# A change to a kernel

A Trainium2 kernel in raw Bass. Each change is traced through the code before it is run; then its result is given, and at the end why.

## The inputs

From the reference program:

~~~python
kernel_name = 'mk_xattn_ffn_d1_seqx_r8_4426e5'
~~~

The reference program's inputs, by name, type and shape:

~~~text
x: float32 [64, 128, 128]
ctx_1024: float32 [64, 120, 128]
mask_BxS2_bf0: bool [64, 120]
L0_xattn_Wq: float32 [128, 128]
L0_xattn_bq: float32 [128]
L0_xattn_Wk: float32 [128, 128]
L0_xattn_bk: float32 [128]
L0_xattn_Wv: float32 [128, 128]
L0_xattn_bv: float32 [128]
L0_xattn_Wo: float32 [128, 128]
L0_xattn_bo: float32 [128]
L0_ffn_Wr: float32 [8, 128]
L0_ffn_W1: float32 [8, 128, 512]
L0_ffn_b1: float32 [8, 512]
L0_ffn_W2: float32 [8, 512, 128]
L0_ffn_b2: float32 [8, 128]
~~~

## The kernel

This version passes the check below. Parts that the changes do not touch are left out, as marked.

~~~python
from contextlib import ExitStack
import concourse.bass as bass
from concourse import mybir
F32 = mybir.dt.float32
F32R = mybir.dt.float32r
U32 = mybir.dt.uint32
I32 = mybir.dt.int32
BF16 = mybir.dt.bfloat16
ALU = mybir.AluOpType
ACT = mybir.ActivationFunctionType
AX = mybir.AxisListType
P = 128
MASKED = -float(2**100)
EPS = 1e-5
# ... lines 15 to 24 left out
def moe_attention(nc, x, ctx, mask, maskT, Wq, Wk, bqk, Wv, bv, Wo, bo, Wr, W1, b12, W2, out):
    S, B, D = x.shape
    KL = ctx.shape[2]
    E, _, HID = W1.shape
    H, DH = 16, 8
    G, J = 4, 4
    R = 32
    NHI, NLO, MSK = 3, 7, 11
    NCH = B // 2
# ... lines 34 to 38 left out
    REGION = NTOK + TB
    SPARE = E * REGION
# ... lines 41 to 47 stand in the diff
    K2 = 2 * KL
    NK = N2 + K2
    NP = 6
    ND = 4
    NC = 3
    with ExitStack() as st:
        sb = lambda name, shape, dt=F32: st.enter_context(nc.sbuf_tensor(name, shape, dt))
        sem = lambda name: st.enter_context(nc.semaphore(name))
        two = lambda name: [sem(f"{name}{k}") for k in range(2)]
        four = lambda name: [sem(f"{name}{k}") for k in range(4)]
        xres = sb("xres", [P, B, D])
        x2s = sb("x2s", [P, N2])
        xn = [sb(f"xn{k}", [P, 2, D]) for k in range(2)]
        rows = [sb(f"rows{k}", [P, 2, 2, ROW]) for k in range(4)]
# ... lines 62 to 64 left out
        dense = [sb(f"dense{k}", [P, G, NK], F32R) for k in range(ND)]
# ... lines 66 to 71 left out
        mx = [sb(f"mx{k}", [P, J, G, 2]) for k in range(2)]
# ... lines 73 to 75 left out
        on = sb("on", [P, H, DH])
# ... lines 77 to 87 left out
        ident = sb("ident", [P, P])
        wrT = sb("wrT", [P, E])
        stats = sb("stats", [P, 4, 6])
        mv = sb("mv", [P, 4, 2])
# ... lines 92 to 100 stand in the diff
        tsum = sb("tsum", [P, 2])
        tinv = sb("tinv", [P, 2])
        tidx = sb("tidx", [P, 2, 8], U32)
        pick = sb("pick", [P, 4])
        hot = sb("hot", [P, 2, 2, E], BF16)
        taken = sb("taken", [P, 2, E], BF16)
        taken2 = sb("taken2", [P, E], BF16)
        before = sb("before", [P, E], BF16)
# ... lines 109 to 111 left out
        eidx = sb("eidx", [P, E])
# ... lines 113 to 117 left out
        idf = sb("idf", [P, 4])
# ... lines 119 to 142 left out
        wsp = sb("wsp", [P, 2, 2, HID], F32R)
        hid = sb("hid", [P, 2, HID])
# ... lines 145 to 160 left out
        bank = [st.enter_context(nc.psum_tensor(f"bank{k}", [P, 512], F32)) for k in range(8)]
# ... lines 162 to 164 left out
        narrow = bank[5]
        small = bank[6:8]
        ysum = (bank[5], bank[7])
        rl_at, pos_at = slice(S, S + 2 * E), slice(S + 2 * E, S + 4 * E)
        w_in, w_in2, wqk_in, bias_in = (sem(k) for k in ("w_in", "w_in2", "wqk_in", "bias_in"))
        dense_set, kb_zero, qb_zero, pad_set = sem("dense_set"), sem("kb_zero"), sem("qb_zero"), sem("pad_set")
        x_in, ctx_in = four("x_in"), [sem(f"ctx_in{k}") for k in range(NC)]
# ... lines 172 to 190 stand in the diff
        zrow_done, spare_done, b_in = sem("zrow_done"), sem("spare_done"), sem("b_in")
        wraw_in, wsplit, wsave = two("wraw_in"), sem("wsplit"), two("wsave")
        cnt_full, tables, tails, tail_done, early_full, led = (
            sem(k) for k in ("cnt_full", "tables", "tails", "tail_done", "early_full", "led"))
        x_tile, w1_tile, w2_tile, b_tile, y_out = four("x_tile"), four("w1_tile"), four("w2_tile"), four("b_tile"), four("y_out")
        xt_full, xt_hi, xt_lo, id_done = (sem(k) for k in ("xt_full", "xt_hi", "xt_lo", "id_done"))
        h_full, h_hi, h_val, h_lo = sem("h_full"), sem("h_hi"), sem("h_val"), sem("h_lo")
        yt_full, yt_taken, yr_full, yr_taken = sem("yt_full"), sem("yt_taken"), sem("yr_full"), sem("yr_taken")
        y_in, fin_a, fin_b = [sem(f"y_in{k}") for k in range(4)], sem("fin_a"), sem("fin_b")
# ... lines 200 to 204 left out
        SLOTS = range(-4, NCH + 4)
        XGROUPS = [(0, 1), (1, 2), (2, 4)] + [(a, a + 4) for a in range(4, NCH, 4)]
        XGROUP = {c: i for i, (a, b) in enumerate(XGROUPS) for c in range(a, b)}
        WUNITS = {2 * u: u for u in range(2 * E)}
        def chunk(c):
            return 0 <= c < NCH
# ... lines 211 to 229 left out
        def _(sp):
            def load_x(i):
                a, b = XGROUPS[i]
# ... lines 233 to 239 stand in the diff
                else:
                    sp.wait_ge(b_full, 8 * (c - ND + 1))
                sp.wait_ge(hi_done, 2 * c + 1)
# ... lines 243 to 248 stand in the diff
                sp.dma_start(d[1::4, :, :].bitcast(F32), comp[:, NK:2 * NK].bitcast(F32)).then_inc(dn_in[c % 2], 16)
            def key_blocks(c):
                if c < 2:
                    sp.wait_ge(kb_zero, c + 1)
                else:
                    sp.wait_ge(w_full, 8 * (c - 1))
# ... lines 255 to 263 stand in the diff
                if c < 2:
                    sp.wait_ge(qb_zero, c + 1)
                else:
                    sp.wait_ge(b_full, 8 * (c - 1))
                for j in range(J):
                    sp.dma_start(qb[c % 2][R * j:R * j + R, j, :, :].bitcast(F32),
                                 dense[c % ND][R * j:R * j + R, :, 0:N2].bitcast(F32)).then_inc(qblk[c % 2], 16)
            def maxima(c):
                sp.wait_ge(nm_split, 2 * c + 2)
                sp.wait_ge(qblk[c % 2], 64 * (c // 2 + 1))
                for half, row in ((0, NHI), (1, NLO)):
                    sp.dma_start(qb[c % 2][row:row + 1].rearrange("a j g (b q) -> a (j g b) q", b=2).bitcast(F32),
                                 negm[c % 2][:, half, :].bitcast(F32)).then_inc(mrow[c % 2], 16)
# ... lines 277 to 286 left out
            sp.dma_start(bob[:, :], bo.rearrange("(a n) -> a n", a=1).to_broadcast([P, D])).then_inc(w_in2, 16)
            sp.wait_ge(mask_f, 1)
            sp.dma_start(maskd.bitcast(F32), maskf[:, :].bitcast(F32)).then_inc(mask_dram, 16)
# ... lines 290 to 299 stand in the diff
                if n == -2:
                    sp.dma_start(wrT[:, :], Wr).then_inc(w_in, 16)
# ... lines 302 to 311 left out
                if n + 1 in WUNITS:
                    u = WUNITS[n + 1]
                    if u >= 2:
# ... lines 315 to 330 stand in the diff
                sp.wait_ge(wsave[w], 16 * E)
            sp.wait_ge(b_in, 16)
# ... lines 333 to 341 left out
            def step(t, n):
# ... lines 343 to 350 left out
                def routed_to(last):
                    for k in range(4):
                        sp.wait_ge(scat[k], 64 * ((last - k) // 4 + 1))
                if n == -1:
                    start = [t + d for d in range(1, 5)]
                    sp.wait_ge(led, 1)
                    first(start[0])
                    routed_to(NCH - 1 - EARLY)
                    load_rows(start[0])
                    second(start[0])
                    first(start[1])
                    second(start[1])
                    routed_to(NCH - 3)
                    load_rows(start[1])
                    sp.wait_ge(b_full, 8 * NCH)
# ... lines 366 to 417 left out
        def _(pool):
# ... lines 419 to 424 left out
            def pads(k):
                g.tensor_copy(dense[k][:, :, 0:N2], ident[:, MSK:MSK + 1].rearrange("p (g a) -> p g a", g=1).to_broadcast([P, G, N2])).then_inc(dense_set, 1)
                g.tensor_copy(dense[k][:, :, N2:NK], ones_k[:, :].rearrange("p (g a) -> p g a", g=1).to_broadcast([P, G, K2])).then_inc(dense_set, 1)
# ... lines 428 to 450 left out
            def add_bias(c):
                pool.wait_ge(lnx_done, c + 1)
                for b in range(2):
                    xb = xres[:, 2 * c + b:2 * c + b + 1, :]
                    last = g.tensor_tensor(xb, xb, bob[:, :].rearrange("p (a d) -> p a d", a=1), ALU.add)
                last.then_inc(xbo_done, 1)
            def scatter(r, parts):
                if 0 in parts:
                    pool.wait_ge(pos_done, r + 1)
                for bk in parts:
                    g.indirect_dma_start(xd, bass.IndirectOffsetOnAxis(ap=posi[r % 4][:, bk:bk + 1], axis=0),
                                         rows[r % 4][:, bk // 2, bk % 2, :], None,
                                         bounds_check=SPARE - 1, oob_is_err=False).then_inc(scat[r % 4], 16)
# ... lines 464 to 516 stand in the diff
                f = t + d
# ... lines 518 to 521 left out
                g.tensor_copy(idt[f.phase][:, :], xrow[f.phase][:, :, D:D + 1].bitcast(I32).rearrange("p n a -> p (n a)")).then_inc(id_done, 1)
# ... lines 523 to 537 left out
        def _(dve):
# ... lines 539 to 549 left out
            def normalise(w):
                src = small[0][:, :].rearrange("p (h r) -> p h r", h=H)
                dve.wait_ge(ott_full, w + 1)
                v.reciprocal(rden[:].rearrange("p g j -> p (g j)"), src[:, :, DH]).then_inc(rc_done, 1)
                dve.wait_ge(rc_done, w + 1)
                dve.wait_ge(ont_full, w)
                v.tensor_tensor(on[:], src[:, :, 0:DH],
                                rden[:].rearrange("p g (j a) -> p (g j) a", a=1).to_broadcast([P, H, DH]),
                                ALU.mult).then_inc(on_done, 1)
            def residual(w):
                dve.wait_ge(wo_full, w + 1)
                dve.wait_ge(xbo_done, w // 2 + 1)
                xb = xres[:, w:w + 1, :].rearrange("p a d -> p (a d)")
                v.tensor_tensor(xb, small[1][:, 0:D], xb, ALU.add).then_inc(x1_done, 1)
            def low(c):
                dve.wait_ge(hi_done, 2 * c + 2)
                for i, (at, to) in enumerate(((slice(0, N2), 0), (slice(N2, NK), NK + N2))):
                    hi = comp[:, NK:NK + N2] if i == 0 else comp[:, N2:NK]
                    v.scalar_tensor_tensor(comp[:, to:to + at.stop - at.start], narrow[:, at], bias_qk[:, i:i + 1], hi,
                                           ALU.add, ALU.subtract).then_inc(lo_done, 1)
            def best(c, u):
                if not chunk(c):
                    return
                b, gg = divmod(u, G)
                m = 8 * c + u
                dve.wait_ge(w_full, m + 1)
                if u == 0:
                    dve.wait_ge(nm_full, max(c - 1, 0))
                v.tensor_reduce(mx[c % 2][:, :, gg, b], wide[m % 2][:, 0:J * KL].rearrange("p (j k) -> p j k", j=J),
# ... lines 579 to 585 stand in the diff
            def todo(n):
                out = []
                if chunk(n + 4):
                    out += [(b, xres[:, 2 * (n + 4) + b:2 * (n + 4) + b + 1, :]) for b in range(2)]
                if chunk(n - 2):
                    out += [(2 + b, xres[:, 2 * (n - 2) + b:2 * (n - 2) + b + 1, :]) for b in range(2)]
                return out
            def moments(n):
# ... lines 594 to 596 left out
                if chunk(n + 4):
                    k = XGROUP[n + 4]
# ... lines 599 to 604 stand in the diff
            def gather(n):
                i = n + 4
                if not todo(n):
# ... lines 608 to 667 stand in the diff
                if k == 0:
                    dve.wait_ge(pos_full, r + 1)
                    v.tensor_tensor(place[:], narrow[:, pos_at].rearrange("p (b e) -> p b e", b=2),
                                    region[:].rearrange("p (a e) -> p a e", a=1).to_broadcast([P, 2, E]), ALU.add).then_inc(pos_taken, 1)
                    if r == NCH - EARLY:
                        dve.wait_ge(early_full, 1)
                    v.tensor_tensor(before[:, :], before[:, :], taken2[:, :], ALU.add).then_inc(pos_chain, 1)
                elif k == 1:
                    dve.wait_ge(pos_taken, r + 1)
                    for b in range(2):
                        last = v.tensor_tensor(placed[:, 2 * b:2 * b + 2, :], hot[:, b, :, :],
# ... lines 679 to 688 left out
            def choose(r):
                dve.wait_ge(rl_full, r + 1)
                lg = narrow[:, rl_at].rearrange("p (b e) -> p b e", b=2)
                for b in range(2):
                    last = v.max(top[:, b, :], lg[:, b, :])
                last.then_inc(top_max, 1)
                dve.wait_ge(top_max, r + 1)
                for b in range(2):
                    last = v.max_index(tidx[:, b, :], top[:, b, :], lg[:, b, :])
                last.then_inc(rl_taken, 1)
                v.tensor_tensor(topd[:], top[:], top[:, :, 0:1].to_broadcast([P, 2, E]), ALU.subtract).then_inc(top_sub, 1)
            def early_lead():
# ... lines 701 to 706 left out
                v.scalar_tensor_tensor(tab_r[:, 0:HEAD], lead[:, 0:1].to_broadcast([1, HEAD]), float(REGION), lead_ofs[:, :],
                                       ALU.mult, ALU.add).then_inc(led, 1)
                link(v.tensor_scalar(lead_at[:, 0:E], eidx[0:1, :], lead[:, 0:1], None, ALU.is_equal))
                put(v.tensor_scalar(lead_row[:, :], lead_at[:, 0:1], float(HEAD * TB), None, ALU.mult))
# ... lines 711 to 755 stand in the diff
            put(v.memset(mv[:], 1.0))
# ... lines 757 to 771 left out
            def output_bias():
                dve.wait_ge(w_in2, 32)
                dve.wait_ge(bo_done, 1)
                v.tensor_tensor(bob[:, :], heads[:, 0:D], bob[:, :], ALU.add).then_inc(bo_done, 1)
# ... lines 776 to 841 left out
        def _(act):
# ... lines 843 to 849 left out
            def exponential(c, t):
                if not chunk(c):
                    return
                i = 8 * c + t
                act.wait_ge(b_full, i + 1)
                if i >= NP:
                    act.wait_ge(pv_done, (i - NP) // 4 + 1)
                if i == 0:
                    act.wait_ge(mcol_done, 1)
                a.activation(pt[i % NP][:].rearrange("p j q -> p (j q)"), scores[t % 2][0:KL, :], ACT.Exp,
                             bias=mcol[:, 2 * c + t // G:2 * c + t // G + 1], scale=SCALE).then_inc(exp_done, 1)
# ... lines 861 to 879 left out
            def take_heads(w):
                act.wait_ge(pv_done, w + 1)
                if w >= 2:
                    act.wait_ge(ott_full, w - 1)
                a.activation(ots[w % 2][:].rearrange("p g q -> p (g q)"), heads[:, :], ACT.Copy).then_inc(ot_taken, 1)
            def take_on(w):
                act.wait_ge(ont_full, w + 1)
                if w:
                    act.wait_ge(wo_full, w)
# ... lines 889 to 895 stand in the diff
                    last = a.activation(xn[f % 2][:, b, :], xres[:, 2 * f + b, :], ACT.Identity,
                                        bias=shift[:, b:b + 1], scale=ys[1][:, b:b + 1])
# ... lines 898 to 904 stand in the diff
                    last = a.activation(rows[r % 4][:, b, 0, 0:D], xres[:, 2 * r + b, :], ACT.Identity,
                                        bias=shift[:, 2 + b:3 + b], scale=ys[1][:, 2 + b:3 + b])
                last.then_inc(ln2_done, 1)
# ... lines 908 to 946 stand in the diff
                if after(n, d, 2):
                    act.wait_ge(h_full, f.count(HC, -HC))
                a.activation(xTh[f.parity], bank[4][:, :], ACT.Copy).then_inc(xt_hi, 1)
# ... lines 950 to 976 left out
        def _(pe):
            t_ = nc.tensor
            pe.wait_ge(ident_done, 2)
            def output_bias():
                pe.wait_ge(w_in, 2 * 16)
# ... lines 982 to 991 stand in the diff
            def project(c):
                pe.wait_ge(hx_done, c + 1)
                if c == 0:
# ... lines 995 to 1004 stand in the diff
                pe.wait_ge(ctx_in[p % NC], 16 * (p // NC + 1))
                t_.matmul(narrow[:, 0:N2], wraw[:, 0, :], xT[c % 2][:, :], start=True, stop=True)
# ... lines 1007 to 1049 stand in the diff
                    pe.wait_ge(w_free, m - 1)
                t_.matmul(wide[m % 2][:, 0:J * KL].rearrange("p (j k) -> p j k", j=J), dense[c % ND][:, g, b * S:(b + 1) * S],
                          kb[c % 2][:, :, g, b * KL:(b + 1) * KL], start=True, stop=True).then_inc(w_full, 1)
            def by_key(c, t):
# ... lines 1054 to 1063 left out
            def weigh(w):
                c, b = divmod(w, 2)
                pe.wait_ge(exp_done, 4 * w + 4)
                if w == 0:
                    pe.wait_ge(bo_done, 2)
                else:
                    pe.wait_ge(ot_taken, w)
                if b == 0:
                    pe.wait_ge(v_taken, c + 1)
                for g in range(G):
                    for j in range(J):
                        last = t_.matmul(heads[R * j:R * j + R, g * S:(g + 1) * S], vs[c % 2][:, b, G * g + j, :],
                                         pt[(4 * w + g) % NP][:, j, :], start=True, stop=True, tile_position=(0, R * j))
# ... lines 1077 to 1099 stand in the diff
                    last = t_.matmul(narrow[:, rl_at.start + b * E:rl_at.start + (b + 1) * E], x2s[:, b * S:(b + 1) * S],
# ... lines 1101 to 1110 stand in the diff
                    last = t_.matmul(dst, ones[:, :], before[:, :], start=False, stop=b == 0)
                    if b:
                        last = t_.matmul(dst, ones[:, :], taken[:, 0, :], start=False, stop=True)
# ... lines 1114 to 1169 stand in the diff
                if not (n == -1 and d == 1):
                    pe.wait_ge(xt_lo, f.count(1))
# ... lines 1172 to 1176 left out
            pe.wait_ge(pos_chain, 3 * NCH - 2)
            pe.wait_ge(x2t_taken, NCH)
# ... lines 1179 to 1220 left out
def laid_out(inputs):
    import numpy as np
    a = {name: np.asarray(value) for name, value in inputs.items()}
    E, HID, D = a['L0_ffn_W2'].shape
# ... lines 1225 to 1239 left out
def kernel(**inputs):
# ... lines 1241 to 1250 left out
    B, S, D = inputs["x"].shape
# ... lines 1252 to 1255 left out
~~~

## The check

Each version is built for the chip and then run in the instruction-level simulator with its race detector on. The run must end, and the outputs must be finite and agree with the reference within bounds. A version can fail by a data race, a semaphore race, a deadlock, NaN or inf, wrong values, a read of memory that it has not written, or a refusal by the build. The simulator fills memory that was never written with NaN and refuses most reads of bytes that still belong to an earlier tile.

## Change 1, to the kernel above

~~~diff
--- before.py
+++ after.py
@@ -41,7 +41,7 @@
     ROW = D + 4
     NOWHERE = 1 << 20
     HEAD = 3
-    EARLY = 3
+    EARLY = 4
     NQ = B // TN
     SCALE = float(DH) ** -0.5
     N2 = 2 * S
@@ -92,9 +92,9 @@
         ve = sb("ve", [P, 4])
         minus_half = sb("minus_half", [P, 4])
         ys = [sb(f"y{k}", [P, 4]) for k in range(2)]
-        yy = sb("yy", [P, 4])
+        yy = [sb(f"yy{k}", [P, 4]) for k in range(3)]
+        neg = sb("neg", [P, 4])
         shift = sb("shift", [P, 4])
-        vyy = sb("vyy", [P, 4])
         top = sb("top", [P, 2, 8])
         topd = sb("topd", [P, 2, 8])
         tope = sb("tope", [P, 2, 8])
@@ -172,19 +172,20 @@
         mask_in, mask_f, mask_dram, mcol_done = sem("mask_in"), sem("mask_f"), sem("mask_dram"), sem("mcol_done")
         mask_row = two("mask_row")
         ident_done, bo_done, half_done, vs_zero = sem("ident_done"), sem("bo_done"), sem("half_done"), sem("vs_zero")
-        st_done, ag_done, ve_done, root_done, nt_done, lnx_done, ln2_done, dve_chain = (
-            sem(k) for k in ("st_done", "ag_done", "ve_done", "root_done", "nt_done", "lnx_done", "ln2_done", "dve_chain"))
+        st_done, ag_done, ln_chain, nt_done, lnx_done, ln2_done, dve_chain = (
+            sem(k) for k in ("st_done", "ag_done", "ln_chain", "nt_done", "lnx_done", "ln2_done", "dve_chain"))
         tx_full, hx_done, pj_full, hi_done, lo_done, xbo_done = (
             sem(k) for k in ("tx_full", "hx_done", "pj_full", "hi_done", "lo_done", "xbo_done"))
         w_full, w_free = sem("w_full"), sem("w_free")
-        dn_in, qblk, kblk, mrow = two("dn_in"), two("qblk"), two("kblk"), two("mrow")
+        dn_in, qblk, kblk, kfirst, mrow = two("dn_in"), two("qblk"), two("kblk"), two("kfirst"), two("mrow")
         v_full, v_taken = sem("v_full"), sem("v_taken")
         nm_full, nm_split = sem("nm_full"), sem("nm_split")
         b_full, exp_done, pv_done = sem("b_full"), sem("exp_done"), sem("pv_done")
         ot_taken, ott_full, rc_done, on_done = sem("ot_taken"), sem("ott_full"), sem("rc_done"), sem("on_done")
         ont_full, ont_taken, wo_full, x1_done = sem("ont_full"), sem("ont_taken"), sem("wo_full"), sem("x1_done")
         x2t_full, x2t_taken, rl_full, rl_taken = sem("x2t_full"), sem("x2t_taken"), sem("rl_full"), sem("rl_taken")
-        top_max, top_sub, top_exp, top_chain, routed = (sem(k) for k in ("top_max", "top_sub", "top_exp", "top_chain", "routed"))
+        top_max, top_sub, top_exp, pick_chain, share_chain, routed = (
+            sem(k) for k in ("top_max", "top_sub", "top_exp", "pick_chain", "share_chain", "routed"))
         pos_full, pos_taken, pos_chain, pos_done, kept = (
             sem(k) for k in ("pos_full", "pos_taken", "pos_chain", "pos_done", "kept"))
         scat, rows2 = four("scat"), sem("rows2")
@@ -233,7 +234,7 @@
                 sp.dma_start(xres[:, 2 * a:2 * b, :], x[:, 2 * a:2 * b, :]).then_inc(x_in[i % 4], 16)
             def load_ctx(p):
                 sp.dma_start(ctxr[p % NC][:, :, :], ctx[:, 4 * p:4 * p + 4, :].rearrange("d (c b) k -> d c (b k)", c=2)).then_inc(ctx_in[p % NC], 16)
-            def spread(c):
+            def spread_high(c):
                 d = dense[c % ND][:]
                 if c < ND:
                     sp.wait_ge(dense_set, 2 * (c + 1))
@@ -243,6 +244,8 @@
                 sp.dma_start(d[2::4, :, 0:N2].bitcast(F32), comp[:, NK:NK + N2].bitcast(F32)).then_inc(dn_in[c % 2], 16)
                 sp.wait_ge(hi_done, 2 * c + 2)
                 sp.dma_start(d[2::4, :, N2:NK].bitcast(F32), comp[:, N2:NK].bitcast(F32)).then_inc(dn_in[c % 2], 16)
+            def spread_low(c):
+                d = dense[c % ND][:]
                 sp.wait_ge(lo_done, 2 * c + 1)
                 sp.dma_start(d[0::4, :, :].bitcast(F32), comp[:, 0:NK].bitcast(F32)).then_inc(dn_in[c % 2], 16)
                 sp.wait_ge(lo_done, 2 * c + 2)
@@ -255,9 +258,11 @@
                 sp.wait_ge(dn_in[c % 2], 64 * (c // 2 + 1))
                 for j in range(J):
                     sp.dma_start(kb[c % 2][R * j:R * j + R, j, :, :].bitcast(F32),
-                                 dense[c % ND][R * j:R * j + R, :, N2:NK].bitcast(F32)).then_inc(kblk[c % 2], 16)
+                                 dense[c % ND][R * j:R * j + R, :, N2:NK].bitcast(F32)).then_inc((kblk if j else kfirst)[c % 2], 16)
             def mask_rows(c):
-                sp.wait_ge(kblk[c % 2], 64 * (c // 2 + 1))
+                if c == 0:
+                    sp.wait_ge(mask_dram, 16)
+                sp.wait_ge(kfirst[c % 2], 16 * (c // 2 + 1))
                 sp.dma_start(kb[c % 2][MSK:MSK + 1].rearrange("a j g n -> a (j g) n").bitcast(F32),
                              maskd.bitcast(F32)[2 * c:2 * c + 2, :].rearrange("(a g b) k -> a g (b k)", a=1, g=1).to_broadcast([1, G * J, K2])).then_inc(mask_row[c % 2], 16)
             def query_blocks(c):
@@ -290,10 +295,6 @@
             def slot(n):
                 if chunk(n + 1):
                     query_blocks(n + 1)
-                if n == -2:
-                    sp.wait_ge(mask_dram, 16)
-                if chunk(n + 2):
-                    mask_rows(n + 2)
                 if n == -3:
                     load_x(3)
                     load_ctx(1)
@@ -315,16 +316,19 @@
                         sp.wait_ge(wsplit, 2 * u - 2)
                     sp.dma_start(hid[:, u % 2, :], (W1, W2)[u % 2][u // 2]).then_inc(wraw_in[u % 2], 16)
                 if chunk(n + 3):
-                    spread(n + 3)
+                    spread_high(n + 3)
+                if chunk(n + 1):
+                    maxima(n + 1)
+                if chunk(n + 3):
+                    spread_low(n + 3)
                 if n - 1 in WUNITS:
                     u = WUNITS[n - 1]
                     sp.wait_ge(wsplit, 2 * u + 2)
                     sp.dma_start(wd[u // 2].rearrange("p (k w n) -> p k w n", k=2, w=2)[:, :, u % 2, :].bitcast(F32),
                                  wsp[:, :, u % 2, :].bitcast(F32)).then_inc(wsave[u % 2], 16)
-                if chunk(n + 1):
-                    maxima(n + 1)
                 if chunk(n + 3):
                     key_blocks(n + 3)
+                    mask_rows(n + 3)
             for n in SLOTS:
                 slot(n)
             for w in range(2):
@@ -464,53 +468,67 @@
             def root(n):
                 i = n + 4
                 pool.wait_ge(ag_done, i + 1)
-                if i:
-                    pool.wait_ge(nt_done, 4 * i)
-                g.tensor_scalar(ve[:, :], mv[:, :, 1], 1.0, EPS, ALU.mult, ALU.add).then_inc(ve_done, 1)
-                pool.wait_ge(ve_done, i + 1)
-                g.tensor_tensor(ys[0][:, :], ve[:, :], minus_half[:, :], ALU.pow).then_inc(root_done, 1)
+                g.tensor_scalar(ve[:, :], mv[:, :, 1], 1.0, EPS, ALU.mult, ALU.add).then_inc(ln_chain, 1)
+                pool.wait_ge(ln_chain, 6 * i + 1)
+                g.tensor_tensor(ys[0][:, :], ve[:, :], minus_half[:, :], ALU.pow).then_inc(ln_chain, 1)
+                pool.wait_ge(ln_chain, 6 * i + 2)
+                g.tensor_tensor(yy[0][:, :], ve[:, :], ys[0][:, :], ALU.mult).then_inc(ln_chain, 1)
+                pool.wait_ge(ln_chain, 6 * i + 3)
+                g.tensor_tensor(yy[1][:, :], yy[0][:, :], ys[0][:, :], ALU.mult).then_inc(ln_chain, 1)
+                pool.wait_ge(ln_chain, 6 * i + 4)
+                g.tensor_scalar(yy[2][:, :], yy[1][:, :], 0.5, -1.5, ALU.mult, ALU.add).then_inc(ln_chain, 1)
+                pool.wait_ge(ln_chain, 6 * i + 5)
+                g.tensor_tensor(neg[:, :], yy[2][:, :], ys[0][:, :], ALU.mult).then_inc(ln_chain, 1)
+                pool.wait_ge(ln_chain, 6 * i + 6)
+                if chunk(n + 3):
+                    pool.wait_ge(lnx_done, n + 4)
+                if chunk(n - 3):
+                    pool.wait_ge(ln2_done, n - 2)
+                g.tensor_scalar(ys[1][:, :], neg[:, :], -1.0, 0.0, ALU.mult, ALU.add)
+                g.tensor_tensor(shift[:, :], mv[:, :, 0], neg[:, :], ALU.mult).then_inc(nt_done, 1)
             pool.wait_ge(half_done, 1)
             pool.wait_ge(pad_set, 1)
             pads(0)
+            def copy_rows(r):
+                pool.wait_ge(ln2_done, r + 1)
+                rw = rows[r % 4]
+                g.tensor_scalar(rw[:, :, 1, 0:D], rw[:, :, 0, 0:D], 1.0, 0.0, ALU.mult, ALU.add).then_inc(rows2, 1)
+                g.tensor_scalar(rw[:, :, :, D:D + 1].bitcast(I32).rearrange("p b k a -> p (b k a)"), idf[:, :], 1.0, 0.0, ALU.mult, ALU.add).then_inc(rows2, 1)
+                pool.wait_ge(rows2, 3 * r + 2)
+                g.tensor_scalar(idf[:, :], idf[:, :], 1.0, 4.0, ALU.mult, ALU.add).then_inc(rows2, 1)
+                pool.wait_ge(rows2, 3 * r + 3)
+            def split_weights(u):
+                e, w = divmod(u, 2)
+                pool.wait_ge(wraw_in[w], 16 * (e + 1))
+                if e >= 1:
+                    pool.wait_ge(wsave[w], 16 * e)
+                g.tensor_scalar(wsp[:, 0, w, :], hid[:, w, :], 1.0, 0.0, ALU.mult, ALU.add).then_inc(wsplit, 1)
+                pool.wait_ge(wsplit, 2 * u + 1)
+                g.tensor_tensor(wsp[:, 1, w, :], hid[:, w, :], wsp[:, 0, w, :], ALU.subtract).then_inc(wsplit, 1)
             def slot(n):
-                if chunk(n - 4):
-                    scatter(n - 4, (1,) if chunk(n - 1) else (1, 2, 3) if n < NCH + 3 else ())
+                if n == -4:
+                    pads(1)
+                late = chunk(n - 5) and n <= NCH
+                if late:
+                    scatter(n - 5, (2,))
+                if chunk(n - 3):
+                    copy_rows(n - 3)
+                if chunk(n):
+                    if n == 0:
+                        pool.wait_ge(bo_done, 2)
+                    add_bias(n)
+                if late:
+                    scatter(n - 5, (3,))
                 if n <= NCH + 1:
                     root(n)
-                if n == -4:
-                    pads(1)
                 if n == -3:
                     pads(2)
                     pads(3)
                     set_up()
-                if chunk(n - 4) and chunk(n - 1):
-                    scatter(n - 4, (2,))
-                if chunk(n):
-                    if n == 0:
-                        pool.wait_ge(bo_done, 2)
-                    add_bias(n)
-                if chunk(n - 4) and chunk(n - 1):
-                    scatter(n - 4, (3,))
                 if n in WUNITS:
-                    u = WUNITS[n]
-                    e, w = divmod(u, 2)
-                    pool.wait_ge(wraw_in[w], 16 * (e + 1))
-                    if e >= 1:
-                        pool.wait_ge(wsave[w], 16 * e)
-                    g.tensor_scalar(wsp[:, 0, w, :], hid[:, w, :], 1.0, 0.0, ALU.mult, ALU.add).then_inc(wsplit, 1)
-                    pool.wait_ge(wsplit, 2 * u + 1)
-                    g.tensor_tensor(wsp[:, 1, w, :], hid[:, w, :], wsp[:, 0, w, :], ALU.subtract).then_inc(wsplit, 1)
-                if chunk(n - 2):
-                    r = n - 2
-                    pool.wait_ge(ln2_done, r + 1)
-                    rw = rows[r % 4]
-                    g.tensor_scalar(rw[:, :, 1, 0:D], rw[:, :, 0, 0:D], 1.0, 0.0, ALU.mult, ALU.add).then_inc(rows2, 1)
-                    g.tensor_scalar(rw[:, :, :, D:D + 1].bitcast(I32).rearrange("p b k a -> p (b k a)"), idf[:, :], 1.0, 0.0, ALU.mult, ALU.add).then_inc(rows2, 1)
-                    pool.wait_ge(rows2, 3 * r + 2)
-                    g.tensor_scalar(idf[:, :], idf[:, :], 1.0, 4.0, ALU.mult, ALU.add).then_inc(rows2, 1)
-                    pool.wait_ge(rows2, 3 * r + 3)
-                if chunk(n - 3):
-                    scatter(n - 3, (0,) if n < NCH + 2 else range(4))
+                    split_weights(WUNITS[n])
+                if chunk(n - 4):
+                    scatter(n - 4, (0, 1) if n < NCH else range(4))
             for n in SLOTS:
                 slot(n)
             def keep_places(t, n, d):
@@ -579,7 +597,7 @@
                                 op=ALU.max, axis=AX.X).then_inc(w_free, 1)
             def minus_max(c):
                 dve.wait_ge(nm_full, c + 1)
-                nsrc = narrow[0:J * G * 2, 0:S]
+                nsrc = small[1][0:J * G * 2, 0:S]
                 v.tensor_scalar(negm[c % 2][:, 0, :], nsrc, -1.0, None, ALU.mult).then_inc(nm_split, 1)
                 dve.wait_ge(nm_split, 2 * c + 1)
                 v.scalar_tensor_tensor(negm[c % 2][:, 1, :], nsrc, -1.0, negm[c % 2][:, 0, :], ALU.mult, ALU.subtract).then_inc(nm_split, 1)
@@ -599,6 +617,8 @@
                     dve.wait_ge(x_in[k % 4], 16 * (k // 4 + 1))
                 if chunk(n - 2):
                     dve.wait_ge(x1_done, 2 * (n - 2) + 2)
+                if i:
+                    dve.wait_ge(ag_done, i)
                 for b, src in todo(n):
                     last = v.bn_stats(stats[:, b, :], src.rearrange("p a d -> p (a d)"))
                 last.then_inc(st_done, 1)
@@ -608,60 +628,42 @@
                     return
                 dve.wait_ge(st_done, i + 1)
                 if i:
-                    dve.wait_ge(nt_done, 4 * i)
+                    dve.wait_ge(nt_done, i)
                 for b, _ in todo(n):
                     last = v.bn_aggr(mv[:, b, :], stats[:, b, :])
                 last.then_inc(ag_done, 1)
-            def newton(n, k):
-                i = n + 4
-                if not todo(n):
-                    return
-                if k == 0:
-                    dve.wait_ge(root_done, i + 1)
-                    last = v.tensor_tensor(yy[:, :], ys[0][:, :], ys[0][:, :], ALU.mult)
-                elif k == 1:
-                    dve.wait_ge(nt_done, 4 * i + 1)
-                    last = v.scalar_tensor_tensor(vyy[:, :], yy[:, :], -0.5, ve[:, :], ALU.mult, ALU.mult)
-                elif k == 2:
-                    dve.wait_ge(nt_done, 4 * i + 2)
-                    if chunk(n + 3):
-                        dve.wait_ge(lnx_done, n + 4)
-                    if chunk(n - 3):
-                        dve.wait_ge(ln2_done, n - 2)
-                    last = v.scalar_tensor_tensor(ys[1][:, :], vyy[:, :], 1.5, ys[0][:, :], ALU.add, ALU.mult)
-                else:
-                    dve.wait_ge(nt_done, 4 * i + 3)
-                    last = v.scalar_tensor_tensor(shift[:, :], mv[:, :, 0], -1.0, ys[1][:, :], ALU.mult, ALU.mult)
-                last.then_inc(nt_done, 1)
             def route(r, k):
                 if not chunk(r):
                     return
                 if k == 0:
                     dve.wait_ge(rl_taken, r + 1)
-                    v.tensor_copy(pick[:, :].rearrange("p (b k) -> p b k", b=2), tidx[:, :, 0:2]).then_inc(top_chain, 1)
+                    v.tensor_copy(pick[:, :].rearrange("p (b k) -> p b k", b=2), tidx[:, :, 0:2]).then_inc(pick_chain, 1)
                 elif k == 1:
-                    dve.wait_ge(top_exp, r + 1)
-                    v.tensor_reduce(tsum[:, :], tope[:], op=ALU.add, axis=AX.X).then_inc(top_chain, 1)
-                elif k == 2:
-                    dve.wait_ge(top_chain, 6 * r + 2)
-                    v.reciprocal(tinv[:, :], tsum[:, :]).then_inc(top_chain, 1)
-                elif k == 3:
+                    dve.wait_ge(pick_chain, 4 * r + 1)
                     if r:
                         dve.wait_ge(pos_done, r)
                     v.tensor_tensor(hot[:].rearrange("p b k e -> p (b k) e"), pick[:, :].rearrange("p (k a) -> p k a", a=1).to_broadcast([P, 4, E]),
-                                    eidx[:].rearrange("p (a e) -> p a e", a=1).to_broadcast([P, 4, E]), ALU.is_equal).then_inc(top_chain, 1)
+                                    eidx[:].rearrange("p (a e) -> p a e", a=1).to_broadcast([P, 4, E]), ALU.is_equal).then_inc(pick_chain, 1)
+                elif k == 2:
+                    dve.wait_ge(pick_chain, 4 * r + 2)
+                    if r:
+                        dve.wait_ge(pos_chain, 3 * r)
+                    v.tensor_tensor(taken[:], hot[:, :, 0, :], hot[:, :, 1, :], ALU.add).then_inc(pick_chain, 1)
+                elif k == 3:
+                    dve.wait_ge(pick_chain, 4 * r + 3)
+                    v.tensor_tensor(taken2[:, :], taken[:, 0, :], taken[:, 1, :], ALU.add).then_inc(pick_chain, 1)
                 elif k == 4:
-                    dve.wait_ge(top_chain, 6 * r + 4)
+                    dve.wait_ge(top_exp, r + 1)
+                    v.tensor_reduce(tsum[:, :], tope[:], op=ALU.add, axis=AX.X).then_inc(share_chain, 1)
+                elif k == 5:
+                    dve.wait_ge(share_chain, 2 * r + 1)
+                    v.reciprocal(tinv[:, :], tsum[:, :]).then_inc(share_chain, 1)
+                else:
+                    dve.wait_ge(share_chain, 2 * r + 2)
                     dve.wait_ge(ln2_done, r + 1)
                     v.tensor_tensor(rows[r % 4][:, :, :, D + 1], tope[:, :, 0:2],
                                     tinv[:].rearrange("p (b a) -> p b a", a=1).to_broadcast([P, 2, 2]),
                                     ALU.mult).then_inc(routed, 1)
-                    if r:
-                        dve.wait_ge(pos_chain, 3 * r)
-                    v.tensor_tensor(taken[:], hot[:, :, 0, :], hot[:, :, 1, :], ALU.add).then_inc(top_chain, 1)
-                else:
-                    dve.wait_ge(top_chain, 6 * r + 5)
-                    v.tensor_tensor(taken2[:, :], taken[:, 0, :], taken[:, 1, :], ALU.add).then_inc(top_chain, 1)
             def position(r, k):
                 if not chunk(r):
                     return
@@ -711,45 +713,42 @@
                 put(v.tensor_tensor(lead_step[:, :], lead_at[:, 1:E + 1], lead_at[:, 0:E], ALU.subtract))
                 settle()
             def slot(n):
+                if chunk(n - 1):
+                    normalise(2 * n - 2)
+                if chunk(n - 2):
+                    residual(2 * n - 3)
+                route(n - 4, 0)
                 best(n + 1, 4)
+                route(n - 4, 1)
+                best(n + 1, 5)
+                route(n - 4, 2)
+                moments(n)
+                route(n - 4, 3)
+                gather(n)
+                position(n - 4, 0)
+                best(n + 1, 6)
+                best(n + 1, 7)
+                position(n - 4, 1)
+                route(n - 4, 4)
                 if chunk(n - 1):
-                    normalise(2 * (n - 1))
-                moments(n)
-                best(n + 1, 5)
-                route(n - 3, 0)
-                gather(n)
-                route(n - 3, 1)
-                best(n + 1, 6)
-                route(n - 3, 2)
-                route(n - 3, 3)
-                newton(n, 0)
-                best(n + 1, 7)
-                newton(n, 1)
-                route(n - 3, 4)
+                    normalise(2 * n - 1)
+                if chunk(n + 1):
+                    minus_max(n + 1)
                 if chunk(n + 3):
                     low(n + 3)
-                newton(n, 2)
-                route(n - 3, 5)
-                newton(n, 3)
+                route(n - 4, 5)
+                best(n + 2, 0)
+                position(n - 4, 2)
+                route(n - 4, 6)
+                best(n + 2, 1)
+                position(n - 4, 3)
                 if chunk(n - 1):
-                    residual(2 * (n - 1))
-                best(n + 2, 0)
-                if chunk(n - 1):
-                    normalise(2 * (n - 1) + 1)
-                if chunk(n + 1):
-                    minus_max(n + 1)
-                best(n + 2, 1)
+                    residual(2 * n - 2)
                 best(n + 2, 2)
-                position(n - 3, 0)
-                position(n - 3, 1)
                 best(n + 2, 3)
-                position(n - 3, 2)
-                if chunk(n - 1):
-                    residual(2 * (n - 1) + 1)
-                position(n - 3, 3)
-                if chunk(n - 2):
-                    choose(n - 2)
-                if n - 3 == NCH - 1 - EARLY:
+                if chunk(n - 3):
+                    choose(n - 3)
+                if n - 4 == NCH - 1 - EARLY:
                     early_lead()
             dve.wait_ge(ident_done, 2)
             v.tensor_tensor(ones_k[:, :], ident[:, NHI:NHI + 1], ident[:, NLO:NLO + 1], ALU.add).then_inc(pad_set, 1)
@@ -889,7 +888,7 @@
                 a.activation(onT[:, :], small[1][:, 0:S], ACT.Copy).then_inc(ont_taken, 1)
             def norm_x(n):
                 f = n + 4
-                act.wait_ge(nt_done, 4 * f + 4)
+                act.wait_ge(nt_done, f + 1)
                 if f >= 2:
                     act.wait_ge(tx_full, f - 1)
                 for b in range(2):
@@ -898,7 +897,7 @@
                 last.then_inc(lnx_done, 1)
             def norm_rows(n):
                 r = n - 2
-                act.wait_ge(nt_done, 4 * (n + 4) + 4)
+                act.wait_ge(nt_done, n + 5)
                 if r >= 4:
                     act.wait_ge(scat[r % 4], 64 * (r // 4))
                 for b in range(2):
@@ -908,39 +907,42 @@
             def top_exps(r):
                 act.wait_ge(top_sub, r + 1)
                 a.activation(tope[:].rearrange("p b e -> p (b e)"), topd[:].rearrange("p b e -> p (b e)"), ACT.Exp).then_inc(top_exp, 1)
+            def take_rows(r):
+                act.wait_ge(x2t_full, r + 1)
+                if r:
+                    act.wait_ge(rl_full, r)
+                a.activation(x2s[:, :], small[0][:, 0:N2], ACT.Copy).then_inc(x2t_taken, 1)
             def slot(n):
                 exponential(n, 0)
+                if chunk(n - 4):
+                    top_exps(n - 4)
+                exponential(n, 1)
+                if chunk(n - 1):
+                    take_heads(2 * n - 1)
                 if chunk(n - 3):
-                    top_exps(n - 3)
+                    take_rows(n - 3)
                 if chunk(n + 3):
                     take_x(n + 3)
-                exponential(n, 1)
+                exponential(n, 2)
+                exponential(n, 3)
+                if chunk(n - 1):
+                    take_on(2 * n - 2)
                 if chunk(n + 3):
                     high(n + 3)
-                exponential(n, 2)
-                if chunk(n - 1):
-                    take_heads(2 * (n - 1) + 1)
-                    take_on(2 * (n - 1))
-                exponential(n, 3)
+                exponential(n, 4)
+                exponential(n, 5)
+                if chunk(n):
+                    take_heads(2 * n)
                 if chunk(n + 1):
                     take_values(n + 1)
                 if chunk(n + 4):
                     norm_x(n)
-                exponential(n, 4)
+                exponential(n, 6)
+                if chunk(n - 1):
+                    take_on(2 * n - 1)
+                exponential(n, 7)
                 if chunk(n - 2):
                     norm_rows(n)
-                exponential(n, 5)
-                exponential(n, 6)
-                if chunk(n):
-                    take_heads(2 * n)
-                if chunk(n - 1):
-                    take_on(2 * (n - 1) + 1)
-                exponential(n, 7)
-                if chunk(n - 2):
-                    act.wait_ge(x2t_full, n - 1)
-                    if n >= 3:
-                        act.wait_ge(rl_full, n - 2)
-                    a.activation(x2s[:, :], small[0][:, 0:N2], ACT.Copy).then_inc(x2t_taken, 1)
             def upper_x(t, n, d):
                 f = t + d
                 act.wait_ge(xt_full, f.count(1, 1))
@@ -982,10 +984,13 @@
                 pe.wait_ge(w_in2, 32)
                 t_.matmul(heads[:, 0:D], bvT[:, :], wraw[:, 3, :], start=True, stop=True).then_inc(bo_done, 1)
             def turn_chunk(f):
+                n = f - 3
                 pe.wait_ge(lnx_done, f + 1)
                 pe.wait_ge(hx_done, f)
-                if f >= 5:
-                    pe.wait_ge(x1_done, 2 * (f - 5) + 2)
+                if chunk(n - 2):
+                    pe.wait_ge(x1_done, 2 * n - 2)
+                elif chunk(n):
+                    pe.wait_ge(nm_split, 2 * n + 2)
                 for b in range(2):
                     last = t_.transpose(small[1][:, b * S:(b + 1) * S], xn[f % 2][:, b, :], ident[:, :])
                 last.then_inc(tx_full, 1)
@@ -995,10 +1000,6 @@
                     pe.wait_ge(wqk_in, 32)
                 else:
                     pe.wait_ge(lo_done, 2 * c)
-                if c >= 3:
-                    pe.wait_ge(nm_split, 2 * (c - 3) + 2)
-                if c >= 6:
-                    pe.wait_ge(rl_taken, c - 5)
                 if c >= 7:
                     pe.wait_ge(pos_taken, c - 6)
                 p = c // 2
@@ -1007,43 +1008,49 @@
                 t_.matmul(narrow[:, N2:NK], wraw[:, 1, :], ctxr[p % NC][:, c % 2, :], start=True, stop=True).then_inc(pj_full, 1)
             def values(c):
                 if c >= 2:
-                    pe.wait_ge(on_done, 2 * (c - 2) + 1)
-                elif c == 0:
+                    pe.wait_ge(on_done, 2 * (c - 1))
+                elif c == 1:
+                    pe.wait_ge(v_taken, 1)
+                else:
                     pe.wait_ge(w_in, 2 * 16)
                 for b in range(2):
                     last = t_.matmul(small[0][0:KL, b * D:(b + 1) * D],
                                      ctxr[(c // 2) % NC][:, c % 2, b * KL:(b + 1) * KL], wraw[:, 2, :], start=True, stop=True)
                 last.then_inc(v_full, 1)
             def turn_heads(w):
+                c, b = divmod(w, 2)
                 pe.wait_ge(ot_taken, w + 1)
-                c, b = divmod(w, 2)
-                if b:
-                    if chunk(c + 2):
-                        pe.wait_ge(v_taken, c + 3)
-                    else:
-                        pe.wait_ge(on_done, w)
-                elif chunk(c - 2):
+                if b == 0 and chunk(c + 1):
+                    pe.wait_ge(v_taken, c + 2)
+                elif b and chunk(c - 2):
                     pe.wait_ge(x2t_taken, c - 1)
-                elif w:
+                else:
                     pe.wait_ge(on_done, w)
-                else:
-                    pe.wait_ge(v_taken, 2)
                 for g in range(G):
                     last = t_.transpose(small[0][:, g * P:(g + 1) * P], ots[w % 2][:, g, :], ident[:, :])
                 last.then_inc(ott_full, 1)
             def turn_on(w):
+                c, b = divmod(w, 2)
                 pe.wait_ge(on_done, w + 1)
-                pe.wait_ge(x1_done, w)
+                if b:
+                    pe.wait_ge(x1_done, w)
+                elif chunk(c + 4):
+                    pe.wait_ge(hx_done, c + 5)
+                else:
+                    pe.wait_ge(x1_done, w)
                 t_.transpose(small[1][:, 0:S], on[:].rearrange("p h d -> p (h d)"), ident[:, :]).then_inc(ont_full, 1)
             def project_out(w):
+                c, b = divmod(w, 2)
                 pe.wait_ge(ont_taken, w + 1)
+                if b == 0 and chunk(c + 2):
+                    pe.wait_ge(nm_split, 2 * (c + 2) + 2)
                 t_.matmul(small[1][:, 0:D], onT[:, :], wraw[:, 3, :], start=True, stop=True).then_inc(wo_full, 1)
             def by_query(c, u):
                 if not chunk(c):
                     return
                 b, g = divmod(u, G)
                 if u == 0:
-                    pe.wait_ge(kblk[c % 2], 64 * (c // 2 + 1))
+                    pe.wait_ge(kblk[c % 2], 48 * (c // 2 + 1))
                     pe.wait_ge(mask_row[c % 2], 16 * (c // 2 + 1))
                 m = 8 * c + u
                 if m >= 2:
@@ -1077,23 +1084,25 @@
                 last.then_inc(pv_done, 1)
             def turn_maxima(c):
                 pe.wait_ge(w_free, 8 * c + 8)
-                if chunk(c + 2):
-                    pe.wait_ge(lo_done, 2 * (c + 2) + 2)
-                elif chunk(c - 4):
-                    pe.wait_ge(rl_taken, c - 3)
-                t_.transpose(narrow[0:J * G * 2, 0:S], mx[c % 2][:].rearrange("p j g b -> p (j g b)"), ident[:, :]).then_inc(nm_full, 1)
+                if chunk(c - 2):
+                    pe.wait_ge(ont_taken, 2 * (c - 2) + 1)
+                else:
+                    pe.wait_ge(hx_done, c + 3)
+                t_.transpose(small[1][0:J * G * 2, 0:S], mx[c % 2][:].rearrange("p j g b -> p (j g b)"), ident[:, :]).then_inc(nm_full, 1)
             def turn_rows(r):
                 pe.wait_ge(ln2_done, r + 1)
-                pe.wait_ge(on_done, min(2 * (r + 1) + 2, 2 * NCH))
+                pe.wait_ge(on_done, min(2 * (r + 2) + 1, 2 * NCH))
+                if r:
+                    pe.wait_ge(x2t_taken, r)
                 for b in range(2):
                     last = t_.transpose(small[0][:, b * S:(b + 1) * S], rows[r % 4][:, b, 0, 0:D], ident[:, :])
                 last.then_inc(x2t_full, 1)
             def logits(r):
                 pe.wait_ge(x2t_taken, r + 1)
+                if chunk(r + 6):
+                    pe.wait_ge(lo_done, 2 * (r + 6) + 2)
                 if r:
                     pe.wait_ge(pos_taken, r)
-                else:
-                    pe.wait_ge(nm_split, 2 * (r + 3) + 2)
                 if r == 0:
                     pe.wait_ge(w_in, 3 * 16)
                 for b in range(2):
@@ -1101,10 +1110,8 @@
                                      wrT[:, :], start=True, stop=True)
                 last.then_inc(rl_full, 1)
             def earlier(r):
-                pe.wait_ge(top_chain, 6 * r + 6)
+                pe.wait_ge(pick_chain, 4 * r + 4)
                 pe.wait_ge(rl_taken, r + 1)
-                if chunk(r + 4):
-                    pe.wait_ge(nm_split, 2 * (r + 4) + 2)
                 for b in range(2):
                     dst = narrow[:, pos_at.start + b * E:pos_at.start + (b + 1) * E]
                     t_.matmul(dst, tri[:, :], taken[:, b, :], start=True, stop=False)
@@ -1114,56 +1121,58 @@
                 last.then_inc(pos_full, 1)
             def slot(n):
                 by_key(n, 0)
+                by_key(n, 1)
+                if chunk(n - 2):
+                    project_out(2 * n - 3)
                 by_query(n + 1, 4)
+                by_query(n + 1, 5)
+                if chunk(n - 1):
+                    weigh(2 * n - 1)
+                if n == -1:
+                    output_bias()
+                if chunk(n - 3):
+                    turn_rows(n - 3)
                 if chunk(n + 3):
                     turn_chunk(n + 3)
-                by_key(n, 1)
-                by_query(n + 1, 5)
+                if chunk(n - 4):
+                    earlier(n - 4)
+                by_key(n, 2)
+                by_key(n, 3)
+                by_query(n + 1, 6)
+                by_query(n + 1, 7)
                 if chunk(n - 1):
-                    weigh(2 * (n - 1) + 1)
-                if n == -1:
-                    output_bias()
+                    turn_on(2 * n - 2)
                 if chunk(n + 3):
                     project(n + 3)
-                by_key(n, 2)
-                by_query(n + 1, 6)
                 if chunk(n - 1):
-                    turn_on(2 * (n - 1))
-                if chunk(n + 1):
-                    values(n + 1)
-                by_key(n, 3)
-                by_query(n + 1, 7)
-                if chunk(n - 1):
-                    project_out(2 * (n - 1))
+                    turn_heads(2 * n - 1)
                 by_key(n, 4)
-                by_query(n + 2, 0)
-                if chunk(n - 1):
-                    turn_heads(2 * (n - 1) + 1)
+                by_key(n, 5)
                 if chunk(n + 1):
                     turn_maxima(n + 1)
-                by_key(n, 5)
+                by_query(n + 2, 0)
                 by_query(n + 2, 1)
                 if chunk(n):
                     weigh(2 * n)
+                if chunk(n - 1):
+                    project_out(2 * n - 2)
+                if chunk(n + 1):
+                    values(n + 1)
                 by_key(n, 6)
+                by_key(n, 7)
                 by_query(n + 2, 2)
-                if chunk(n - 1):
-                    turn_on(2 * (n - 1) + 1)
-                if chunk(n - 2):
-                    turn_rows(n - 2)
-                if chunk(n - 3):
-                    earlier(n - 3)
-                by_key(n, 7)
                 by_query(n + 2, 3)
                 if chunk(n - 1):
-                    project_out(2 * (n - 1) + 1)
-                if chunk(n - 2):
-                    logits(n - 2)
+                    turn_on(2 * n - 1)
+                if chunk(n - 3):
+                    logits(n - 3)
                 if chunk(n):
                     turn_heads(2 * n)
-                if n - 3 == NCH - 1 - EARLY:
-                    pe.wait_ge(pos_chain, 3 * (n - 3) + 1)
+                if n - 4 == NCH - 1 - EARLY:
+                    pe.wait_ge(pos_chain, 3 * (n - 4) + 1)
                     t_.matmul(wide[0][:, 0:E], ones[:, :], before[:, :], start=True, stop=True).then_inc(early_full, 1)
+            for n in SLOTS:
+                slot(n)
             def turn_x(t, n, d):
                 f = t + d
                 pe.wait_ge(x_tile[f.phase], f.turns(16))
~~~

### Trace

1. The hunks in order.
- EARLY goes 3 to 4.
- `yy` becomes three tiles, `neg` is new, `vyy` goes.
- Semaphores: `ve_done`, `root_done`, `top_chain` go; `ln_chain`, `kfirst`, `pick_chain`, `share_chain` come.
- SP: `spread` is split in two; `kblk`'s first block counts on `kfirst`; `mask_rows` moves beside `key_blocks`; `maxima` moves earlier.
- Pool: Newton step moves here; `copy_rows` and `split_weights` become functions; scatters are re-timed.
- DVE: `newton` goes, `route` gets seven parts, maxima are read from `small[1]` (bank7) instead of `narrow` (bank5), slot reordered.
- ACT: `nt_done` counts one per round, slot reordered.
- PE: waits changed for bank5, bank6, bank7; slot reordered; and after `slot`, `for n in SLOTS: slot(n)` is added before `def turn_x`.

2. Newton on Pool. Six `ln_chain` increments per round, waits 6i+1 to 6i+6, each on the preceding producer. Algebra: yy2 = 0.5·v·y² − 1.5, neg = yy2·y, ys1 = −neg = y(1.5 − 0.5·v·y²), shift = mean·neg = −mean·ys1. Right. May round i overwrite `neg` while round i−1 still reads it? `ag_done` i+1 follows DVE's `dve.wait_ge(nt_done, i)`, which closes it. ACT waits `nt_done` f+1 and n+5, both i+1. `stats` is guarded by `ag_done` ≥ i. All operands are SBUF, legal for GpSimd.

3. Blocks. `kblk` gets j = 1..3, 48 per turn, and `by_query` waits 48·(c//2+1). `kfirst` gets 16, and `mask_rows` waits 16·(c//2+1), then writes row MSK = 11, which lies in block j = 0's rows 0..31. No row of another block is touched. Count and rows agree.

4. Scatters. Chunk r takes parts (0,1) at n = r+4 when n < NCH, so r ≤ NCH−5; parts 2 and 3 follow at n = r+5 ≤ NCH, the same set. Others take all four at once. Each chunk gives 64 to `scat`, which agrees with `norm_rows` and `routed_to`. The early lead fires at n−4 = NCH−5 on both DVE and PE.

5. Bank5 after the removed waits. `project(c)` runs in slot c−3. The last logits before it are r = c−7 in slot c−4; `earlier(c-7)` precedes it in the same slot and waits `rl_taken` c−6, and `pos_taken` c−6 is waited for c ≥ 7. `logits(r)` waits `lo_done` for chunk r+6, just projected. `pick_chain` gets four per chunk and `earlier` waits 4r+4. This order is sound for a single walk of the slots.

6. Bank7. `turn_maxima` waits `ont_taken` 2(c−2)+1, after `turn_on` in that slot; `project_out` of even w waits `nm_split` 2(c+2)+2; the next `turn_on(2n-1)` waits `x1_done` 2n−1; `turn_chunk` waits `x1_done` 2n−2 after `project_out(2n-3)`, whose residual is number 2n−2. Each overwrite follows its reader.

7. Bank6. `turn_heads(2n-1)` waits `v_taken` or `on_done`; `values(n+1)` waits `on_done` 2n, which is normalise(2n−1) complete; `turn_heads(2n)` waits `v_taken` n+2; `turn_rows(n-3)` waits `on_done` 2n−1, normalise(2n−2). `turn_heads(2n-1)` with c = n−1 waits `x2t_taken` c−1 = n−2, the row turn of that slot. Consistent.

8. The added PE loop. Where did the earlier version walk its slots? The old hunk covers lines 1114 to 1169. There `slot` ends with the `early_full` matmul and the next line is `def turn_x`, with no call. Lines 1169 to 1171 are `turn_x`'s own first lines. Line 1177, `pe.wait_ge(pos_chain, 3 * NCH - 2)`, stands at the body's indentation and needs `earlier` of the last chunks to have run on this same queue, or PE would block for ever. So the earlier version, which passes, must walk the slots inside 1172 to 1176, after `turn_x`. Those lines are left out, but no other place is open to the call, and five lines hold the rest of `turn_x` plus a two-line loop. The diff deletes nothing there. The new version therefore runs SLOTS on PE twice; SP, Pool, DVE and ACT run them once.

9. Is the second walk harmless? All `wait_ge` values of that walk were already reached in the first, so nothing stops it. The end of the first walk is n = NCH+3, where `earlier(NCH-1)` writes `pos_at` of `narrow` and increments `pos_full` to NCH. DVE then does `dve.wait_ge(pos_full, r + 1)` and reads `narrow[:, pos_at]`. Nothing later in that PE slot waits for `pos_taken` = NCH: by_key, by_query, weigh and logits are all out of range.

10. The second walk begins: n = −4 has no PE work with in-range chunks. At n = −3, `turn_chunk(0)` waits `lnx_done` 1 and `hx_done` 0, both long met, and writes bank7. `project(0)` waits `hx_done` 1, `wqk_in` 32 and `ctx_in` 16, all met, and skips the `pos_taken` wait because c < 7. It writes `narrow[:, 0:N2]`, columns 0 to 2S. `pos_at` starts at S+2E, so it falls inside that range (for S = 128, before 256), and in any case it is the same bank5.

11. So a PE write to bank5 and DVE's read of positions for chunk NCH−1 are ordered by no semaphore. The Trainium skill's PSUM page says two engines on one bank and quadrant at once is a collision the hardware does not arbitrate, and that the kernel must guard by semaphore. Is it a hang instead? The second walk's waits are already met, so PE goes on. A semaphore race? Waits of the other engines in the slots were met by the first walk's increments in PE order, so that is not the first trouble.

12. The second walk's later `project`, `values` and `weigh` write their banks again, and `ctxr`, `xn`, `pt` hold later chunks' data. These come after the first conflict.

13. Weighing: the re-timed work itself traced clean at the places checked. The duplicated PE walk is the fault, inferred from where the old call must stand, and its first effect is an unordered write of bank5 against DVE's read of the last positions. Forecast: the race detector reports a data race; wrong values rank behind it.

Verdict before the run: it fails with a data race (chance of passing: 12 in 100).

### Result

The version failed with a data race.

~~~text
RaceCondition: Single-core race (core 0)
WRITE(rows0) without proper synchronization with prior op WRITE(rows0) which is DVE instruction #1369, but this WRITE is only synchronized with DVE instructions through #1345. The current op is SDMA packets on HWDGE queue of SP (qSPDynamicHW) engines 0,1,2,3,4,5,6,7,8,9,10,11,12,13,14,15 (#550 on engine 0).
Prior Instruction I-6902 : DVE TensorTensor wait:S[ln2_done]>=29 out=[dt.float32@rows0_set+129:[[528, 128], [132, 4]]] in=[dt.float32@tope_set:[[16, 128], [8, 2], [1, 2]], dt.float32@tinv_set:[[2, 128], [1, 2], [0, 2]]] op=AluOpType.mult  update:S[routed]++1
Current Instruction I-1034 :  SP DMACopy out=[dt.float32@rows0_set:[[528, 128], [1, 528]], R64[SP_bcreg0_lo:SP_bcreg0_hi]] in=[dt.float32@xd_set:R[SP_tmp_1032][[528, 128], [1, 528]], R64[SP_bcreg0_lo:SP_bcreg0_hi]] queue=qSPDynamicHW mode=Copy oob_is_err=True cce_op=AluOpType.bypass single_packet=False ant_dge_precooked=True  update:S[x_tile0]+=16
~~~

## Trying a fix

DVE TensorTensor #1369 (`wait:S[ln2_done]>=29`, update `routed`) writes chunk 28's shares into `rows0`; SP's DMA, updating `x_tile0`, overwrites it. The DVE wait makes r 28, hence slot 28 % 4 = 0. `rows0` is NCH - 4's slot if, as is likely, NCH is 32. With `EARLY = 4`, `routed_to(NCH - 1 - EARLY)` stops at 27: `scat[0]` reaches only 64 * 7, covering chunk 24; before, 28 gave 64 * 8. The lead may come early, but reusing the buffer needs chunk NCH - 4 scattered. Waiting there keeps `EARLY`; `routed_to(NCH - 3)` already covers slot 1. Separately, trace step 8's second PE walk likely remains behind this stop: the old call likely stands in lines 1172 to 1176, so the added one goes.

~~~diff
--- before.py
+++ after.py
@@ -360,5 +360,5 @@
                     sp.wait_ge(led, 1)
                     first(start[0])
-                    routed_to(NCH - 1 - EARLY)
+                    routed_to(NCH - 4)
                     load_rows(start[0])
                     second(start[0])
@@ -1172,6 +1172,4 @@
                     pe.wait_ge(pos_chain, 3 * (n - 4) + 1)
                     t_.matmul(wide[0][:, 0:E], ones[:, :], before[:, :], start=True, stop=True).then_inc(early_full, 1)
-            for n in SLOTS:
-                slot(n)
             def turn_x(t, n, d):
                 f = t + d
~~~

`scat[0]` at 512 counts all four scatters of chunk 28, which follow its `routed` write through `pos_done`, so the load is ordered after the old contents. The scatters do not wait for SP at this point, so no cycle is seen. Removing the added walk rests on left-out lines; if they hold no call, PE stalls at `pos_chain` and the run deadlocks. Another tail race may still show, so the weight is moderate. Chance of passing: 68 in 100.

The patched version passed the check.

The pass confirms that the two hunks together suffice. The `routed_to(NCH - 4)` hunk cures the reported race: the first load again waits for the chunk it waited for before, giving up its earlier start, while `EARLY = 4` and the earlier lead stay. The order through `pos_done` and the old PE call rested on left-out lines. Neither hunk was tested alone, and the patched version was not run on a chip.

## Why change 1 failed

The rule comes from the code and the message: a wait that guards a reused buffer must cover the buffer's last user, whatever lets the new work start. Before the change `EARLY` 3 made one expression serve both as the point of the lead and as that guard.

A chip could be harmed: rows still to be scattered could be replaced by loaded ones, and the Trainium skill's DMA page gives only the awaited semaphore as order.

The second fault has its own rule: an engine's walk of the slots must be issued once, as its semaphores count one walk. With the added loop gone the patched version still passes, and PE's wait for `3 * NCH - 2` needs a walk before it, so one stands in the left-out lines and the failing version had two. What the second walk would do first was not shown.

The trace in hindsight. Right outcome by a wrong cause: no step tested `routed_to(NCH - 1 - EARLY)`.

Deciding step: 8, which chose the second PE walk from left-out lines. The patched version drops the two added lines and passes, so its inference of an existing call holds.

Step 4, "agrees with `norm_rows` and `routed_to`": 64 per chunk is right, but for k = 0 the wait asks 448 where rows0 needs 512.

Step 7, "`turn_heads(2n-1)` waits `v_taken` or `on_done`": odd w waits `x2t_taken` or `on_done`, as the step's own last case has it.

Step 13, "The duplicated PE walk is the fault": it is a separate fault. The reported race is on rows0, between SP and DVE. The second walk was never run without the first fault, so the bank5 conflict of steps 9 to 11 stays unsettled.

To carry over. When a constant that sets how early work starts is changed, recompute every wait that uses it, above all one that also guards a reused buffer: check that the last chunk in that slot is still covered.
